# A change to a kernel

A Trainium2 kernel in raw Bass. Each change is traced through the code before it is run; then its result is given, and at the end why.

## The inputs

From the reference program:

~~~python
kernel_name = 'mk_adaln_d2_jaxref_r4_989a66'
~~~

The reference program's inputs, by name, type and shape:

~~~text
L0_attn_x: float32 [8, 1024, 256]
L0_attn_W_qkv: float32 [256, 768]
L0_attn_W_out: float32 [256, 256]
L0_ffn_w_gate: float32 [704, 256]
L0_ffn_w_up: float32 [704, 256]
L0_ffn_w_down: float32 [256, 704]
L0_c: float32 [8, 256]
L0_wmod: float32 [256, 1536]
L1_attn_W_in: float32 [1024, 256]
L1_attn_conv_w: float32 [512, 1, 4]
L1_attn_conv_b: float32 [512]
L1_attn_W_x: float32 [96, 512]
L1_attn_W_dt: float32 [512, 64]
L1_attn_b_dt: float32 [512]
L1_attn_log_A: float32 [512, 16]
L1_attn_D_param: float32 [512]
L1_attn_W_out: float32 [256, 512]
L1_attn_ln_w: float32 [256]
L1_attn_ln_b: float32 [256]
L1_ffn_base_W: float32 [256, 256]
L1_ffn_base_b: float32 [256]
L1_ffn_shared_A: float32 [16, 256]
L1_ffn_shared_B: float32 [256, 16]
L1_ffn_routed_A: float32 [6, 16, 256]
L1_ffn_routed_B: float32 [6, 256, 16]
L1_ffn_router_W: float32 [6, 256]
L1_ffn_router_b: float32 [6]
L1_c: float32 [8, 256]
L1_wmod: float32 [256, 1536]
~~~

## The kernel

This version passes the check below. Parts that the changes do not touch are left out, as marked.

~~~python
import math
from contextlib import ExitStack
import numpy as np
import concourse.bass as bass
from concourse import mybir
F32 = mybir.dt.float32
BF16 = mybir.dt.bfloat16
I32 = mybir.dt.int32
ALU = mybir.AluOpType
ACT = mybir.ActivationFunctionType
AX = mybir.AxisListType
P = 128
T, D = 1024, 256
KD = D // P
QT = T // P
NH, HD = 16, 16
CH = 512
CT = CH // P
HG = 4
NG = NH // HG
VW = 32
NPART = 3
NPROD = 6
NROW = NPROD * HD
EDGE = 64
# ... lines 26 to 31 stand in the diff
K_PARTS = (0, 1, 0, 2, 0, 1)
class At:
    def __init__(self, base, unroll, k):
        self.base, self.unroll, self.k = base, unroll, k
    def back(self, n):
        return At(self.base, self.unroll, self.k - n)
    def times(self, n, c=0):
        if isinstance(self.base, int):
            return n * (self.base * self.unroll + self.k) + c
        assert n * self.k + c >= 0
        return self.base * (n * self.unroll) + (n * self.k + c)
    def over(self, n, m=1, c=0):
        assert self.unroll % n == 0
        v = m * (self.k // n) + c
        if isinstance(self.base, int):
            return self.base * (m * self.unroll // n) + v
        assert v >= 0
        return self.base * (m * self.unroll // n) + v
def wait(eng, sem, value):
    if not isinstance(value, int) or value > 0:
        eng.wait_ge(sem, value)
def wait_before(eng, sem, value, passed):
# ... lines 54 to 60 left out
def pipeline(eng, step, total, unroll, first, lag):
    for s in range(total + lag):
        step(At(s // unroll, unroll, s % unroll), s < total, s)
def setup(nc, A, S, K):
    sems = []
    with ExitStack() as local:
        def sb(name, shape, dt=F32):
            return local.enter_context(nc.sbuf_tensor(name, shape, dt))
# ... lines 69 to 81 left out
        id_set, id_done, tr_done, ev_done = sem("id_set"), sem("id_done"), sem("col_tr"), sem("col_ev")
        alp = K["alp"]
        al, alr, edge = sb("al", [P, P]), sb("alr", [P, 2, P]), sb("edge", [P, 2, T], BF16)
        al_in, al_step, edge_set, ones = sem("al_in"), sem("al_step"), sem("edge_set"), sem("ones")
        block = local.enter_context(nc.Block())
        @block.sync
        def _(sp):
            with nc.allow_non_contiguous_dma(reason="a few thousand elements, once"):
                for l in range(2):
                    for k in range(KD):
                        sp.dma_start(ct[:, l, k, :], A[f"L{l}_c"][:, k * P:(k + 1) * P].rearrange("b p -> p b")).then_inc(c_in, 16)
            sp.dma_start(al[:, :], A["alibi"]).then_inc(al_in, 16)
            for l in range(2):
                sp.dma_start(wmod[:, l, :, :], A[f"L{l}_wmod"].rearrange("(k p) n -> p k n", p=P)).then_inc(w_in, 16)
            sp.wait_ge(mod_done, 4)
            sp.dma_start(S["mod"], mod[:, :, :, :]).then_inc(mod_st, 16)
            sp.wait_ge(ones, 2)
            sp.wait_ge(al_step, 5)
            sp.wait_ge(mod_st, 16)
        @block.gpsimd
        def _(pool):
# ... lines 103 to 114 stand in the diff
                               base=own - EDGE, pattern=[[1, T]], channel_multiplier=-EDGE).then_inc(edge_set, 1)
            pool.affine_select(out=k_edge, in_=k_edge, compare_op=ALU.is_ge, fill=0.0,
                               base=own, pattern=[[1, T]], channel_multiplier=-EDGE).then_inc(edge_set, 1)
# ... lines 118 to 124 stand in the diff
            act.activation(sct[:, :, :, :], ct[:, :, :, :], ACT.Silu).then_inc(silu_done, 1)
            act.wait_ge(edge_set, 6)
            for i, rows in enumerate((K["QS"], K["KS"])):
                rows = rows[NROW:KROWS, :, :, :].rearrange("p g h t -> p (g h) t")
                act.activation(rows, edge[NROW:KROWS, i, :].unsqueeze(1).to_broadcast(rows.shape), ACT.Copy).then_inc(ones, 1)
        @block.tensor
        def _(pe):
            pe.wait_ge(silu_done, 1)
            pe.wait_ge(w_in, 32)
            pe.wait_ge(id_done, 1)
            for l in range(2):
                wait(pe, mod_raw, l)
                for n in range(3):
                    for k in range(KD):
                        last = pe.matmul(psM[:, n, :], sct[:, l, k, :], wmod[:, l, k, n * 512:(n + 1) * 512],
                                         start=(k == 0), stop=(k == KD - 1))
                last.then_inc(mm_done, 1)
            pe.wait_ge(mod_done, 4)
            j = 0
            for (l, v) in ((0, SA), (0, CA), (1, SB), (1, CB)):
                for k in range(KD):
                    if j >= 4:
                        pe.wait_ge(ev_done, j - 3)
                    pe.transpose(psT[j % 4][:, 0:B], mod[:, l, v, k * P:(k + 1) * P], K["ident"][0:B, 0:B]).then_inc(tr_done, 1)
                    j += 1
        @block.vector
        def _(dve):
            dve.memset(edge[:, 0, :], MASKED).then_inc(edge_set, 1)
            dve.memset(edge[:, 1, :], 1.0).then_inc(edge_set, 1)
            dve.wait_ge(edge_set, 5)
            dve.memset(edge[NROW:NROW + 2 * NPART, :, :], 1.0).then_inc(edge_set, 1)
# ... lines 156 to 165 left out
            for l in range(2):
# ... lines 167 to 171 left out
                dve.tensor_scalar(sgn[:, l, :, :], gates, 0.0, 2.0, ALU.is_ge, ALU.mult).then_inc(mod_sgn, 1)
# ... lines 173 to 177 left out
                dve.scalar_tensor_tensor(out=gates, in0=sgn[:, l, :, :], scalar=-1.0, in1=gates, op0=ALU.add, op1=ALU.mult).then_inc(mod_done, 1)
                dve.tensor_scalar(scales, scales, 1.0, None, ALU.add).then_inc(mod_done, 1)
# ... lines 180 to 186 left out
def load_unit(sp, S, K, g, b):
    for j in range(NPROD):
        for dst, parts, off in ((K["QS"], Q_PARTS, 0), (K["KS"], K_PARTS, D)):
# ... lines 190 to 192 left out
def project_qkv(nc, A, S, K):
    sems = []
    with ExitStack() as local:
        def sb(name, shape, dt=F32):
            return local.enter_context(nc.sbuf_tensor(name, shape, dt))
# ... lines 198 to 215 left out
        part = sb("a_part", [P, 2, NPART, 4, CH], BF16)
# ... lines 217 to 229 left out
        def roles(at, front, s):
            return (at if front else None, *((at.back(lag) if s >= lag and (not isinstance(at.base, int) or s - lag < total) else None) for lag in (1, 2)))
# ... lines 232 to 234 left out
        def _(sp):
# ... lines 236 to 240 left out
            def step(f, g, c):
                if f is not None and g is None:
                    load(f)
                if f is not None and (not isinstance(f.base, int) or f.base * U + f.k + 1 < total):
                    load(At(f.base, U, f.k + 1))
                if f is not None and isinstance(f.base, int) and f.base == 0 and f.k == 1:
                    for g_ in range(NG):
                        for p in range(NPART):
                            sp.dma_start(K["KS"][NROW + p:NROW + p + 1, g_, :, :], K["alp"][g_ * HG * QT:(g_ + 1) * HG * QT, p, :]).then_inc(S["alp_put"], 16)
# ... lines 250 to 253 left out
                if c is not None:
# ... lines 255 to 257 left out
                    for p in range(NPART):
# ... lines 259 to 267 left out
        def _(dve):
# ... lines 269 to 273 left out
            def step(f, g, c):
                if g is not None:
# ... lines 276 to 279 left out
                    for k in range(KD):
                        last = dve.tensor_scalar(hT[:, sl, k, :], tp[:, k, :], K["ca0"][:, k, bass.ds(b, 1)],
                                                 K["sa0"][:, k, bass.ds(b, 1)], ALU.mult, ALU.add)
# ... lines 283 to 310 left out
        def _(pool):
            pool.wait_ge(half_set, 3)
            def step(f, g, c):
# ... lines 314 to 318 left out
                pool.tensor_tensor(rstd[:, sl, :], mv[:, sl, :, 1], eps[:, :], ALU.add).then_inc(rs_step, 1)
# ... lines 320 to 326 left out
        def _(act):
            act.wait_ge(ones_set, 4)
            def coarse(c, m):
                wait(act, qk_done, c.times(4, m + 1))
                act.activation(part[:, c.k % 2, 0, m, :], qk[:, m, :], ACT.Copy, scale=HD ** -0.5 if m < 2 else 1.0).then_inc(hi_done, 1)
# ... lines 332 to 334 left out
            def step(f, g, c):
# ... lines 336 to 343 left out
                if f is not None:
# ... lines 345 to 347 left out
                    for t in range(CT):
                        last = act.activation(xn[:, sl, t, :], x[:, sl, t, :], ACT.Identity,
                                              bias=nmr[:, sl, t:t + 1], scale=rstd[:, sl, t:t + 1])
# ... lines 351 to 359 left out
        def _(pe):
            pe.wait_ge(w_in, 16)
            def step(f, g, c):
                if g is not None:
# ... lines 364 to 366 left out
                    for t in range(CT):
                        for k in range(KD):
                            last = pe.transpose(tp[:, k, t * P:(t + 1) * P], xn[:, sl, t, k * P:(k + 1) * P], K["ident"][:, :])
# ... lines 370 to 387 left out
def bank_pieces(last):
    pieces = []
    for i in range(QT):
        W = (QT - i) * P
        parts = [(0, CH), (1, W - CH)] if W > CH else [(0, W)]
        for c, w in parts:
            n = HG // 2 if last and i == QT - 1 else CH // w
            pieces += [(i, c, range(h, h + n), w) for h in range(0, HG, n)]
    return pieces
def attend(nc, A, S, K):
    sems = []
    with ExitStack() as local:
        def sb(name, shape, dt=F32):
            return local.enter_context(nc.sbuf_tensor(name, shape, dt))
        def ps(name, shape, dt=F32):
            return local.enter_context(nc.psum_tensor(name, shape, dt))
        def sem(name):
            sems.append(nc.alloc_semaphore(name="b_" + name))
            return sems[-1]
        B = A["L0_attn_x"].shape[0]
        NQ = HG * QT
        total = B * NG
        R0 = NROW
        NDMA = 2 * NPROD + 1
        RING = 3
        QS, KS, V = K["QS"], K["KS"], K["V"]
# ... lines 414 to 419 stand in the diff
        NM, NE_ = len(MAXES), len(EXPS)
        assert NM % RING == 0 and NE_ + 1 == NM
        G_AT = 4
        gT = sb("b_gT", [NQ, 2, P])
        gp = sb("b_gp", [NQ, 2, NPART, P], BF16)
        gr = sb("b_gr", [NQ, 2, P])
        OT = sb("b_OT", [P, T])
        O = sb("b_O", [P, QT, D])
        rden = sb("b_rden", [P, QT, HG])
        pS = ps("b_pS", [P, RING, CH])
        pT = ps("b_pT", [P, RING, CH])
        pO = ps("b_pO", [P, T])
        s_in = S["unit_in"]
        alp_put = S["alp_put"]
        sems += s_in + [alp_put]
        s_mm, s_max, g_tr, g_ev, g_step, g_joined, gc_set, g_parts = (
            sem(n) for n in ("s_mm", "s_max", "g_tr", "g_ev", "g_step", "g_joined", "gc_set", "g_parts"))
        g_put = [sem(f"g_put{g}") for g in range(NG)]
        t_mm, p_done, p_masked, pv_done, passed = sem("t_mm"), sem("p_done"), sem("p_masked"), sem("pv_done"), sem("passed")
        oT_out, o_tr, r_done, o_done, o_st = sem("oT_out"), sem("o_tr"), sem("r_done"), sem("o_done"), [sem("o_st0"), sem("o_st1")]
        block = local.enter_context(nc.Block())
# ... lines 441 to 447 left out
        def is_first(u):
            return isinstance(u.base, int) and u.base == 0 and u.k == 0
        def joined_before(m, u):
            if m is not None:
                return None if is_first(m) else m.back(1)
            n = u.base * NG + u.k + 1
# ... lines 454 to 457 left out
        def is_diagonal(piece):
            i, c, heads, w = piece
            return c * CH + w == (QT - i) * P
# ... lines 461 to 466 left out
        def _(sp):
            for half in range(2):
                sp.sem_inc(o_st[half], 16)
            def load(m):
                wait(sp, pv_done, m.times(QT, -QT * (NG - 1)))
                load_unit(sp, S, K, m.k % NG, m.over(NG))
            def put_maxima(m):
                g, sl = m.k % NG, m.k % 2
                wait(sp, g_parts, m.times(1, 1))
                for p in range(NPART):
                    sp.dma_start(QS[R0 + NPART + p:R0 + NPART + p + 1, g, :, :], gp[:, sl, p, :]).then_inc(g_put[g], 16)
# ... lines 478 to 483 left out
            def step(m, u):
                if m is not None and (not isinstance(m.base, int) or m.base * NG + m.k + 1 < total):
                    load(At(m.base, NG, m.k + 1))
# ... lines 487 to 490 left out
                if turned is not None:
                    store(turned)
            units(sp, step)
            store(LAST)
            for half in range(2):
                sp.wait_ge(o_st[half], 16 * B + 16)
        @block.gpsimd
        def _(pool):
            def split(m):
                g, sl = m.k % NG, m.k % 2
                if not (isinstance(m.base, int) and m.base * NG + m.k < 2):
                    wait(pool, g_put[(m.k - 2) % NG], m.back(2).over(NG, 16 * NPART, 16 * NPART))
                wait_before(pool, g_ev, m.times(1, 1), passed)
                pool.tensor_copy(gp[:, sl, 0, :], gT[:, sl, :]).then_inc(g_step, 1)
                wait(pool, g_step, m.times(3, 1))
                pool.tensor_tensor(gr[:, sl, :], gT[:, sl, :], gp[:, sl, 0, :], ALU.subtract).then_inc(g_step, 1)
                wait_before(pool, g_step, m.times(3, 2), passed)
                pool.tensor_copy(gp[:, sl, 1, :], gr[:, sl, :]).then_inc(g_step, 1)
                wait(pool, g_step, m.times(3, 3))
                pool.tensor_tensor(gp[:, sl, 2, :], gr[:, sl, :], gp[:, sl, 1, :], ALU.subtract).then_inc(g_parts, 1)
            def drop_masked(u, j):
                i, c, heads, w = EXPS[j]
# ... lines 513 to 520 stand in the diff
                    if j == G_AT and joined is not None:
                        split(joined)
                    if u is not None and j in DIAGONALS:
                        drop_masked(u, j)
            units(pool, step)
        @block.tensor
        def _(pe):
            pe.wait_ge(alp_put, 16 * NPART * NG)
            def scores(u, j):
                g, (i, c, heads, w) = u.k % NG, EXPS[j]
                kt = QT - 1 - i
                place = j if j < G_AT else j + 1
                wait(pe, p_done, u.times(NE_, sum((r if r < G_AT else r + 1) <= place - RING for r in range(NE_)) if place >= RING else j - RING + 1))
                if place == G_AT % RING:
                    wait(pe, g_ev, u.times(1, 1))
                if place == G_AT + RING:
                    after = 2 if not isinstance(u.base, int) or u.base * NG + u.k + 1 < total else 1
                    wait(pe, g_ev, u.times(1, after))
                for n, h in enumerate(heads):
                    p = pT[:, place % RING, n * w:(n + 1) * w]
                    last = pe.matmul(p, KS[0:KROWS, g, h, kt * P:(kt + 1) * P], QS[0:KROWS, g, h, c * CH:c * CH + w], start=True, stop=True)
                last.then_inc(t_mm, 1)
            def scores_for_max(m, j):
                g, (qt, c, heads, w) = m.k % NG, MAXES[j]
                wait(pe, s_max, m.times(NM, j - RING + 1))
# ... lines 546 to 554 stand in the diff
                if c == 0:
                    wait(pe, p_masked, u.times(ND, sum(EXPS[j][0] <= i for j in DIAGONALS)))
                    if i == 0:
                        wait(pe, o_done, u.times(1, 0))
                w = min(CH, (kt + 1) * P - c * CH)
                for h in range(HG):
                    last = pe.matmul(pO[h * VW:(h + 1) * VW, c * CH:c * CH + w], V[:, g, kt, h * VW:(h + 1) * VW],
                                     weights(i, h, c, w), start=(i == 0), stop=(i == QT - 1), skip_group_check=True)
                if (c + 1) * CH >= (kt + 1) * P:
                    last.then_inc(pv_done, 1)
            def turn_maxima(m, u):
                wait(pe, g_joined, m.times(1, 1))
                if u is not None:
                    wait(pe, p_done, u.times(NE_, G_AT - RING + 1))
                pe.transpose(pT[0:NQ, G_AT % RING, 0:P], G[:, m.k % 2, :], K["ident"][:, :]).then_inc(g_tr, 1)
            def turn(u):
                wait(pe, oT_out, u.times(1, 1))
                for t in range(QT):
                    last = pe.transpose(pO[:, t * P:(t + 1) * P], OT[:, t * P:(t + 1) * P], K["ident"][:, :])
                last.then_inc(o_tr, 1)
            VALUES = {12: (0, 0), 14: (0, 1), 18: (1, 0), 20: (1, 1), 24: (2, 0), 25: (2, 1), 29: (3, 0), 30: (3, 1), 33: (4, 0)}
            LATE_VALUES = {0: 5, 1: 6, 2: 7}
            def step(m, u):
# ... lines 578 to 580 left out
                if u is not None:
                    wait(pe, g_put[u.k % NG], u.over(NG, 16 * NPART, 16 * NPART))
# ... lines 583 to 600 left out
        def _(act):
            def lift(u):
                wait(act, pv_done, u.times(QT, QT))
                wait(act, o_tr, u.times(1, 0))
                act.activation(OT[:, :], pO[:, :], ACT.Copy).then_inc(oT_out, 1)
            def lift_maxima(m):
                wait(act, g_tr, m.times(1, 1))
                wait(act, g_parts, m.times(1, -1))
                act.activation(gT[:, m.k % 2, :], pT[0:NQ, G_AT % RING, 0:P], ACT.Copy).then_inc(g_ev, 1)
            def step(m, u):
                turned, joined = turned_before(u), joined_before(m, u)
                for j in range(NE_):
# ... lines 613 to 617 left out
                    if u is not None:
                        i, c, heads, w = EXPS[j]
                        place = j if j < G_AT else j + 1
                        wait(act, t_mm, u.times(NE_, j + 1))
                        t = Ps[:, i - SMALL, :, :] if i >= SMALL else Pr[:, i % 2, :, :]
                        act.activation(t[:, heads[0]:heads[-1] + 1, c * CH:c * CH + w],
                                       pT[:, place % RING, 0:len(heads) * w].rearrange("p (h w) -> p h w", w=w), ACT.Exp).then_inc(p_done, 1)
            units(act, step)
            lift(LAST)
        @block.vector
        def _(dve):
            dve.memset(Gc[:, :, :, :], -MASKED).then_inc(gc_set, 1)
            dve.wait_ge(gc_set, 1)
            def normalise(u):
                g = u.k % NG
                o = pO[:, :].rearrange("p (t h c) -> p t h c", h=HG, c=VW)
                wait(dve, o_tr, u.times(1, 1))
                dve.reciprocal(rden[:, :, :], o[:, :, :, HD]).then_inc(r_done, 1)
                wait(dve, r_done, u.times(1, 1))
                if g % 2 == 0:
                    wait(dve, o_st[g // 2], u.over(NG, 16, 16))
                dve.tensor_tensor(O[:, :, g * HG * HD:(g + 1) * HG * HD].rearrange("p t (h c) -> p t h c", h=HG), o[:, :, :, 0:HD],
                                  rden[:, :, :].unsqueeze(3).to_broadcast([P, QT, HG, HD]), ALU.mult).then_inc(o_done, 1)
            def step(m, u):
                turned = turned_before(u)
# ... lines 643 to 651 stand in the diff
                    wait(dve, s_max, m.times(NM, NM))
                    wait(dve, g_tr, m.times(1, -1))
                    dve.tensor_tensor(G[:, m.k % 2, :], Gc[:, m.k % 2, 0, :], Gc[:, m.k % 2, 1, :], ALU.min).then_inc(g_joined, 1)
            units(dve, step)
            normalise(LAST)
    release(nc, sems)
FB = 16
FF = 704
KF = -(-FF // P)
FR = FF - (KF - 1) * P
ROUND = 1.5 * 2.0 ** 22
DOWN = 1.0 - 2.0 ** -23
EXPONENT = 0x7F800000
def blocks(t):
    return t.rearrange("p (b e) -> p b e", e=FB)
def spread(s, n):
    return s.unsqueeze(2).to_broadcast([s.shape[0], n // FB, FB])
def prepare(nc, A, S, K):
    sems = []
    with ExitStack() as local:
        def sb(name, shape, dt=F32):
            return local.enter_context(nc.sbuf_tensor("w_" + name, shape, dt))
# ... lines 674 to 678 left out
        w_out, base, acat = sb("wout", [P, KD, 512]), sb("base", [P, KD, D]), sb("acat", [118, D])
        bcat = sb("bcat", [P, KD, 7, 16])
        W = max(KF * D, KD * FF)
        amax, scale, inv = sb("amax", [P, W // FB]), sb("scale", [P, W // FB]), sb("inv", [P, W // FB])
# ... lines 683 to 697 left out
        for r in range(KD):
            for k in range(4):
                turns.append((w_out[:, r, k * P:(k + 1) * P], K["w_outT"][:, k, r * P:(r + 1) * P]))
            for k in range(KD):
                turns.append((base[:, r, k * P:(k + 1) * P], K["baseT"][:, k, r * P:(r + 1) * P]))
# ... lines 703 to 707 left out
        for n, w in enumerate((gate, up)):
# ... lines 709 to 718 left out
        def _(sp):
# ... lines 720 to 731 left out
            sp.dma_start(base[:, :, :], A["L1_ffn_base_W"].rearrange("(r p) k -> p r k", p=P)).then_inc(turn_in, 16)
# ... lines 733 to 741 left out
        def _(pe):
            pe.wait_ge(turn_in, 16 * (14 + KD * NQB))
            for j, (src, dst) in enumerate(turns):
# ... lines 745 to 749 left out
                pe.transpose(psT[j % 8][0:cols, 0:rows], src, K["ident"][0:rows, 0:rows]).then_inc(tr, 1)
        @block.scalar
        def _(act):
            for j, (src, dst) in enumerate(turns):
# ... lines 754 to 765 left out
        def _(dve):
# ... lines 767 to 774 left out
            for w, n in ((gate, KF * D), (up, KF * D), (down, KD * FF)):
                w = w[:, :, :].rearrange("p r k -> p (r k)")
                m = n // FB
                chained(dve.tensor_reduce(amax[:, 0:m], blocks(w), AX.X, ALU.max, apply_absolute_value=True))
                chained(dve.tensor_scalar(scale[:, 0:m], amax[:, 0:m], 1.0 / 6.0, 1e-12, ALU.mult, ALU.max))
                chained(dve.reciprocal(inv[:, 0:m], scale[:, 0:m]))
# ... lines 781 to 784 left out
                chained(dve.tensor_tensor(v[:, 0:n], v[:, 0:n], e[:, 0:n], ALU.add))
                chained(dve.tensor_tensor(v[:, 0:n], v[:, 0:n], e[:, 0:n], ALU.subtract))
                dve.tensor_tensor(blocks(w), blocks(v[:, 0:n]), spread(scale[:, 0:m], n), ALU.mult).then_inc(q_done, 1)
# ... lines 788 to 790 left out
def feed_forward(nc, A, S, K):
    sems = []
    with ExitStack() as local:
        def sb(name, shape, dt=F32):
            return local.enter_context(nc.sbuf_tensor("c_" + name, shape, dt))
# ... lines 796 to 801 left out
        total, U, FIRST = B * QT, 2 * QT, 12
# ... lines 803 to 828 left out
        def row(at, v):
            return mrow[:, at.k // QT % 2, v - GA, :]
        def run(eng, step):
            def wrapped(at, front, s):
                n = at.base * U + at.k if isinstance(at.base, int) else None
# ... lines 834 to 836 left out
        def _(sp):
            sp.dma_start(w_o[:, :, :], A["L0_attn_W_out"].rearrange("(k p) n -> p k n", p=P)).then_inc(w_in, 16)
            def load(n):
                if n.k % QT == 0:
                    wait(sp, h_done, n.times(1, -QT))
                    sp.dma_start(mrow[:, n.k // QT % 2, :, :].rearrange("p v d -> p (v d)"),
                                 S["mod"][bass.ds(n.over(QT), 1), 0, GA:GB, :].rearrange("b v d -> b (v d)").to_broadcast([P, 3 * D])).then_inc(m_in[n.k // QT % 2], 16)
# ... lines 844 to 847 left out
            def step(a, e, n_, d, b, h_, q, c, o_):
                if a is not None:
                    n = None if not isinstance(a.base, int) else a.base * U + a.k
                    if n == 0:
                        load(a)
                        load(At(a.base, U, a.k + 1))
                    if n is None or n + 2 < total:
                        load(At(a.base, U, a.k + 2))
                    if a.k % QT == 2:
                        m = a.back(2)
                        wait(sp, x2_d, m.times(1, -QT))
                        sp.dma_start(gbrow[:, m.k // QT % 2, :], S["mod"][bass.ds(m.over(QT), 1), 0, GB, :].to_broadcast([P, D])).then_inc(gb_in[m.k // QT % 2], 16)
# ... lines 860 to 866 left out
        def _(pe):
            pe.wait_ge(w_in, 16)
            def step(a, e, n_, d, b, h_, q, c, o_):
# ... lines 870 to 873 left out
                if a is not None:
                    wait(pe, t_in[a.k % 4], a.over(4, 32, 32))
                    for k in range(KD):
                        last = pe.transpose(p_tr[:, 0, k, :], o[:, a.k % OS, k * P:(k + 1) * P], K["ident"][:, :])
                    last.then_inc(o_tr, 1)
                if b is not None:
                    wait(pe, xq_d, b.times(1, 1))
                    for k in range(KD):
                        last = pe.transpose(p_tr[:, 1, k, :], xq[:, b.k % 4, k * P:(k + 1) * P], K["ident"][:, :])
                    last.then_inc(q_tr, 1)
                if c is not None:
                    wait(pe, hq_d, c.times(1, 1))
                    wait(pe, hqT_d, c.times(1, 0))
                    for k in range(KF):
                        w = P if k < KF - 1 else FR
                        last = pe.transpose(p_hT[0:w, k // 4, k % 4 * P:k % 4 * P + P], hq[:, c.k % 4, k * P:k * P + w], K["ident"][:, :])
# ... lines 890 to 913 left out
        def _(act):
            act.wait_ge(half_s, 4)
            def step(a, e, n_, d, b, h_, q, c, o_):
# ... lines 917 to 929 left out
                if n_ is not None:
                    wait(act, rs_done, n_.times(1, 1))
                    wait(act, h_step, n_.times(1, -1))
                    act.activation(xn[:, n_.k % 2, :], x[:, n_.k % XS, :], ACT.Identity, bias=nmr[:, n_.k % 2, :], scale=rstd[:, n_.k % 2, :]).then_inc(xn_done, 1)
# ... lines 934 to 939 left out
                if h_ is not None:
                    wait(act, he_d, h_.times(1, 1))
                    act.activation(he[:, h_.k % 2, :], he[:, h_.k % 2, :], ACT.Relu, bias=floor[:, :], scale=ROUND).then_inc(hm_d, 1)
            run(act, step)
        @block.gpsimd
        def _(pool):
# ... lines 946 to 948 left out
            def step(a, e, n_, d, b, h_, q, c, o_):
# ... lines 950 to 953 left out
                if n_ is not None:
# ... lines 955 to 959 left out
                    pool.tensor_tensor(h[:, sl, :], h[:, sl, :], row(n_, SB), ALU.add).then_inc(h_done, 1)
                if d is not None:
                    sl = d.k % 2
                    wait(pool, xm_d, d.times(1, 1))
                    pool.tensor_tensor(xv[:, sl, :], xv[:, sl, :], xe[:, sl, :], ALU.add).then_inc(xt_d, 1)
# ... lines 965 to 969 left out
                if o_ is not None:
                    wait(pool, og_d, o_.times(1, 1))
                    pool.tensor_tensor(x[:, o_.k % XS, :], x[:, o_.k % XS, :], out_g[:, o_.k % 2, :], ALU.add).then_inc(x2_d, 1)
                if e is not None:
# ... lines 974 to 976 left out
                    pool.tensor_tensor(rstd[:, sl, :], mv[:, sl, 1:2], eps[:, :], ALU.add).then_inc(rs_step, 1)
# ... lines 978 to 982 left out
                if a is not None:
                    wait(pool, gated_d, a.times(1, 1))
                    pool.tensor_tensor(x[:, a.k % XS, :], x[:, a.k % XS, :], gated[:, a.k % 2, :], ALU.add).then_inc(x1_done, 1)
            run(pool, step)
        @block.vector
        def _(dve):
            def step(a, e, n_, d, b, h_, q, c, o_):
                sa, se, sd, sh, so = (0 if t is None else t.k % 2 for t in (a, e, d, h_, o_))
                if d is not None:
                    wait(dve, h_done, d.times(1, 1))
                    dve.tensor_reduce(xa[:, sd, :], blocks(h[:, sd, :]), AX.X, ALU.max, apply_absolute_value=True).then_inc(xa_d, 1)
# ... lines 994 to 1000 left out
                if h_ is not None:
                    wait(dve, hh_d, h_.times(1, 1))
                    dve.tensor_reduce(ha[:, sh, :], blocks(hh[:, sh, :]), AX.X, ALU.max, apply_absolute_value=True).then_inc(ha_d, 1)
# ... lines 1004 to 1034 left out
                if o_ is not None:
                    wait(dve, gb_in[o_.k // QT % 2], o_.over(2 * QT, 16, 16))
                    wait(dve, dn_mm, o_.times(1, 1))
                    wait(dve, x2_d, o_.times(1, -1))
                    dve.tensor_tensor(out_g[:, so, :], p_dn[:, :], gbrow[:, o_.k // QT % 2, :], ALU.mult).then_inc(og_d, 1)
# ... lines 1040 to 1042 left out
                if a is not None:
                    wait(dve, m_in[a.k // QT % 2], a.over(2 * QT, 16, 16))
# ... lines 1045 to 1051 left out
                if h_ is not None:
                    wait(dve, hm_d, h_.times(1, 1))
                    dve.scalar_tensor_tensor(out=hv[:, sh, :], in0=he[:, sh, :], scalar=ROUND, in1=hv[:, sh, :], op0=ALU.add, op1=ALU.add).then_inc(ht_d, 1)
# ... lines 1055 to 1071 left out
def state_space(nc, A, S, K):
    sems = []
    with ExitStack() as local:
        def sb(name, shape, dt=F32):
            return local.enter_context(nc.sbuf_tensor("d_" + name, shape, dt))
# ... lines 1077 to 1114 left out
        def row(at, v, n=CT):
            return mrow[:, at.k // 2 % 2, v, :].unsqueeze(1).to_broadcast([P, n, D])
        def roles(at, is_front, s):
            f = at if s < total and is_front else None
            return f, *((at.back(lag) if s >= lag and (not isinstance(at.base, int) or s - lag < total) else None) for lag in (1, 2, 3))
# ... lines 1120 to 1132 left out
        def _(sp):
# ... lines 1134 to 1145 left out
            def spread_b(at, g):
                rows = S["bs"][g * BG:(g + 1) * BG, tokens(at)]
                sp.dma_start(Bn[:, g % 2, :, :], rows.rearrange("(o n) t -> o n t", o=1).to_broadcast([P, BG, CH])).then_inc(b_in[g % 2], 16)
            def load(f):
                if f.k % 2 == 0:
                    wait_before(sp, h1_d, f.times(1, -2), passed)
                    sp.dma_start(mrow[:, f.k // 2 % 2, SA:CA + 1, :].rearrange("p v d -> p (v d)"),
                                 S["mod"][bass.ds(f.over(2), 1), 1, SA:CA + 1, :].rearrange("b v d -> b (v d)").to_broadcast([P, 2 * D])).then_inc(m_in[f.k // 2 % 2], 16)
                wait_before(sp, front_mm, f.times(NF, TR + KD - NF), passed)
                sp.dma_start(x[:, :, :], tiles(S["x2"][tokens(f), :])).then_inc(x_in, 16)
            def step(at, is_front, s):
# ... lines 1157 to 1187 left out
                if f is not None and f.k % 2 == 0:
                    wait_before(sp, x3_d, f.times(1, -2), passed)
                    sp.dma_start(mrow[:, f.k // 2 % 2, GA, :], S["mod"][bass.ds(f.over(2), 1), 1, GA, :].to_broadcast([P, D])).then_inc(g_in[f.k // 2 % 2], 16)
# ... lines 1191 to 1193 left out
        def _(pe):
            pe.wait_ge(set_up, 1)
            def spread_c(c, n):
# ... lines 1197 to 1203 left out
                pe.matmul(pC[:, :], pick[:, NS + n:NS + n + 1].to_broadcast([96, P]), bc[:, c.k % 2, :], start=True, stop=True).then_inc(c_mm, 1)
# ... lines 1205 to 1231 left out
            def output(e, j):
                if isinstance(e.base, int) and e.base * U + e.k + 2 >= total:
# ... lines 1234 to 1239 left out
                for t in (2 * j, 2 * j + 1):
                    p = pf[:, t % 2 * D:t % 2 * D + D]
                    pe.matmul(p, K["ident"][:, :], h1e[:, t, :], start=True, stop=False)
# ... lines 1243 to 1252 left out
            def turn(f, k):
                wait(pe, xn2, f.times(1, 1))
                p = bank(f, TR + k)
                for t in range(CT):
                    last = pe.transpose(p[:, t * P:(t + 1) * P], x[:, t, k * P:(k + 1) * P], K["ident"][:, :])
# ... lines 1258 to 1292 left out
        def _(act):
# ... lines 1294 to 1296 left out
            def step_decay(c, n, m):
# ... lines 1298 to 1300 left out
                act.activation(dA[:, m % 2, :], dt[:, c.k % 2, m, :], ACT.Exp, scale=decay[:, m, n:n + 1]).then_inc(dA_d, 1)
# ... lines 1302 to 1324 left out
            def normalise(f, j, tiles):
# ... lines 1326 to 1331 left out
                for t in tiles:
                    last = act.activation(x[:, t, :], src[:, t, :], ACT.Identity, bias=nmr[:, j, t:t + 1], scale=rstd[:, j, t:t + 1])
# ... lines 1334 to 1338 left out
            def turned(f, k):
                wait(act, front_mm, f.times(NF, 0))
                act.activation(xnT[:, k, :], bank(f, TR + k), ACT.Identity, bias=ln_b[:, k, :], scale=ln_w[:, k, :]).then_inc(act_read, 1)
# ... lines 1342 to 1352 left out
            def silu(q):
                wait(act, act_read, q.times(NF, CV + MD))
                act.activation(u[:, :, :], u[:, :, :], ACT.Silu).then_inc(silu_u, 1)
                if not (isinstance(q.base, int) and q.base * U + q.k == 0):
# ... lines 1357 to 1379 left out
            def below(q, m):
# ... lines 1381 to 1384 left out
                act.activation(dt[:, q.k % 2, m, :], p, ACT.Relu, bias=b_dt[:, m, :], scale=-1.0).then_inc(act_read, 1)
            def grow(q):
                d = dt[:, q.k % 2, :, :]
                wait(act, act_read, q.times(NF, DT + MD))
                act.activation(d, d, ACT.Exp, bias=v_max[:, :], scale=-1.0).then_inc(exp_d, 1)
            def step_size(q):
                d = dt[:, q.k % 2, :, :]
                wait(act, exp_d, q.times(1, 1))
                act.activation(d, d, ACT.Ln, bias=growth[:, :], scale=GROWTH).then_inc(dt_d, 1)
            def last_gate(c):
                if isinstance(c.base, int) and c.base * U + c.k == total - 1:
# ... lines 1396 to 1409 left out
        def _(pool):
            pool.wait_ge(set_up, 1)
            def weigh(c, n):
# ... lines 1413 to 1417 left out
                pool.tensor_tensor(h[:, n % HS, :, :], h[:, n % HS, :, :], Cn[:, j % 2, :].unsqueeze(1).to_broadcast([P, MD, CH]), ALU.mult).then_inc(hC_pool, 1)
            def unit(c, e, n):
# ... lines 1420 to 1426 left out
                for j in range(2):
                    wait(pool, scanned, c.times(NS * MD, MD * (n - 2) + 2 * j + 2))
                    pool.tensor_tensor(dBu[:, n % 2, 2 * j:2 * j + 2, :], dtu[:, c.k % 2, 2 * j:2 * j + 2, :],
                                       Bn[:, n // BG % 2, n % BG, :].unsqueeze(1).to_broadcast([P, 2, CH]), ALU.mult).then_inc(dBu_d, 1)
                if n - 2 in POOL_C:
                    weigh(c, n - 2)
            def scale_bias(f, j):
                wait(pool, stat, f.times(4, 2 * j + 2))
                wait(pool, xn1 if j == 0 else xn2, f.times(1, 0))
                pool.tensor_tensor(rstd[:, j, :], mv[:, j, :, 1], eps[:, :], ALU.add).then_inc(rs_step, 1)
# ... lines 1437 to 1441 left out
            def shift(f):
# ... lines 1443 to 1446 left out
                pool.tensor_tensor(h1[:, :, :], x[:, :, :], row(f, SA), ALU.add).then_inc(h1_d, 1)
# ... lines 1448 to 1452 left out
            def finish(e):
                wait(pool, e_in, e.times(32, 32))
                wait(pool, ag_d, e.times(2, 2))
                pool.tensor_tensor(x2e[:, :, :], x2e[:, :, :], h1e[:, :, :], ALU.add).then_inc(x3_d, 1)
# ... lines 1457 to 1459 left out
        def _(dve):
            for t, value in ((half, -0.5), (eps, EPS), (minus, -1.0), (growth, GROWTH), (v_max, V_MAX)):
                dve.memset(t[:, :], value).then_inc(const, 1)
            for i in range(3):
                dve.tensor_copy(pick[32 * i:32 * i + 32, :], K["ident_bf"][0:32, 0:32]).then_inc(const, 1)
            for i in range(NQB):
                dve.tensor_copy(eye[i * QB:(i + 1) * QB, :], K["ident"][0:QB, 0:QB]).then_inc(const, 1)
            dve.wait_ge(w_in, 16 * 7)
            dve.wait_ge(const, 9 + NQB)
            dve.tensor_scalar(b_dt[:, :, :], b_dt[:, :, :], -1.0, V_MAX, ALU.mult, ALU.add).then_inc(const, 1)
            for m in range(MD):
                dve.tensor_scalar(diag[:, m, :], eye[:, :], Dp[:, m, :], None, ALU.mult).then_inc(const, 1)
                for j in range(TAPS):
                    dve.tensor_scalar(cdiag[:, m, j, :], K["ident"][:, :], conv_w[:, m, j:j + 1], None, ALU.mult).then_inc(const, 1)
# ... lines 1474 to 1476 left out
            def scan(c, e, n):
# ... lines 1478 to 1483 left out
                for m in range(MD):
# ... lines 1485 to 1488 left out
                    dve.tensor_tensor_scan(h[:, n % HS, m, :], dA[:, m % 2, :], dBu[:, n % 2, m, :], start, ALU.mult, ALU.add).then_inc(scanned, 1)
            def weigh(c, n):
# ... lines 1491 to 1494 left out
                dve.tensor_tensor(h[:, n % HS, :, :], h[:, n % HS, :, :], pC[:, :].unsqueeze(1).to_broadcast([P, MD, CH]), ALU.mult).then_inc(hC_dve, 1)
# ... lines 1496 to 1553 left out
def experts(nc, A, S, K):
    sems = []
    with ExitStack() as local:
        def sb(name, shape, dt=F32):
            return local.enter_context(nc.sbuf_tensor("e_" + name, shape, dt))
# ... lines 1559 to 1586 left out
        def tiles(t, n):
            return t.unsqueeze(2).to_broadcast([P, CT, n])
        @block.sync
        def _(sp):
            sp.dma_start(rb[:, :], A["L1_ffn_router_b"].rearrange("(o e) -> o e", o=1).to_broadcast([P, NE])).then_inc(rb_in, 16)
            def load(n):
                wait(sp, stored[n % XS], n // XS * 16)
                sp.dma_start(x[:, n % XS, :, :], S["x3"][n * CH:(n + 1) * CH, :].rearrange("(t p) d -> p t d", p=P)).then_inc(x_in[n % XS], 16)
                if n % 2 == 0:
                    wait(sp, og_d, n - 2 * (GS - 1))
                    sp.dma_start(gate[:, n // 2 % GS, :], S["mod"][n // 2:n // 2 + 1, 1, GB, :].to_broadcast([P, D])).then_inc(g_in[n // 2 % GS], 16)
# ... lines 1598 to 1610 left out
        def _(pe):
            def step(f, g_, d, c):
                if c is not None:
                    wait(pe, hw_d, 2 * c + 2)
                    wait(pe, hwT_d, c)
                    for t in range(CT):
                        last = pe.transpose(p_hw[0:NHW, t * P:(t + 1) * P], hw[:, c % 2, t, :], K["ident"][:, :])
                    last.then_inc(hw_tr, 1)
                if g_ is not None:
                    wait(pe, xn_d, g_ + 1)
                    wait(pe, hT_d, g_)
                    for k in range(KD):
                        for t in range(CT):
                            last = pe.transpose(p_tr[:, k, t * P:(t + 1) * P], xn[:, g_ % 2, t, k * P:(k + 1) * P], K["ident"][:, :])
# ... lines 1625 to 1642 left out
        def _(act):
            def step(f, g_, d, c):
# ... lines 1645 to 1651 left out
                if f is not None:
# ... lines 1653 to 1655 left out
                    for t in range(CT):
                        last = act.activation(xn[:, sl, t, :], x[:, f % XS, t, :], ACT.Identity, bias=nmr[:, sl, t:t + 1], scale=rstd[:, sl, t:t + 1])
# ... lines 1658 to 1660 left out
        def _(pool):
            pool.wait_ge(const, 8)
            def step(f, g_, d, c):
                if f is not None:
# ... lines 1665 to 1667 left out
                    pool.tensor_tensor(rstd[:, sl, :], mv[:, sl, :, 1], eps[:, :], ALU.add).then_inc(rs_step, 1)
# ... lines 1669 to 1673 left out
                if c is not None:
                    wait(pool, og_d, c + 1)
                    pool.tensor_tensor(x[:, c % XS, :, :], x[:, c % XS, :, :], og[:, c % 2, :, :], ALU.add).then_inc(out_d, 1)
            chunks(step)
        @block.vector
        def _(dve):
# ... lines 1680 to 1688 left out
            def step(f, g_, d, c):
# ... lines 1690 to 1700 left out
                if d is not None:
                    wait(dve, a_mm, d + 1)
                    wait(dve, ex_d, d)
                    dve.tensor_tensor(lg[:, :, :], p_a[:, d % 2, :, NA:NA + NE], rb[:, :].unsqueeze(1).to_broadcast([P, CT, NE]), ALU.add).then_inc(soft, 1)
# ... lines 1705 to 1707 left out
                    dve.tensor_reduce(mx[:, :], lg[:, :, :], AX.X, ALU.max).then_inc(soft, 1)
# ... lines 1709 to 1721 left out
                if d is not None:
                    wait(dve, ex_d, d + 1)
                    picked(dve.tensor_reduce(sm[:, :], ex[:, d % 2, :, :], AX.X, ALU.add))
# ... lines 1725 to 1728 left out
                if g_ is not None:
# ... lines 1730 to 1732 left out
                    dve.tensor_scalar(hT[:, g_ % HS_, 0, :], p_tr[:, 0, :], K["cb1"][:, 0, b:b + 1], K["sb1"][:, 0, b:b + 1], ALU.mult, ALU.add)
# ... lines 1734 to 1740 left out
                if g_ is not None:
                    dve.tensor_scalar(hT[:, g_ % HS_, 1, :], p_tr[:, 1, :], K["cb1"][:, 1, b:b + 1], K["sb1"][:, 1, b:b + 1], ALU.mult, ALU.add).then_inc(hT_d, 1)
                if d is not None:
# ... lines 1744 to 1750 left out
                    picked(dve.tensor_reduce(wsum[:, :], w[:, :, :], AX.X, ALU.add))
                    pick_wait()
                    picked(dve.tensor_scalar(wsum[:, :], wsum[:, :], 1e-6, None, ALU.add))
# ... lines 1754 to 1756 left out
                    picked(dve.tensor_tensor(w[:, :, :], w[:, :, :], tiles(wsum[:, :], NE), ALU.mult))
                    pick_wait()
                    dve.tensor_tensor(hw[:, d % 2, :, RK:NA].rearrange("p t (e r) -> p t e r", r=RK), p_a[:, d % 2, :, RK:NA].rearrange("p t (e r) -> p t e r", r=RK),
                                      w[:, :, :].unsqueeze(3).to_broadcast([P, CT, NE, RK]), ALU.mult).then_inc(hw_d, 1)
                if c is not None:
                    wait(dve, g_in[c // 2 % GS], c // 2 // GS * 16 + 16)
                    wait(dve, o_mm, c + 1)
                    wait(dve, out_d, c - 1)
                    dve.tensor_tensor(og[:, c % 2, :, :], p_o[:, :, :], gate[:, c // 2 % GS, :].unsqueeze(1).to_broadcast([P, CT, D]), ALU.mult).then_inc(og_d, 1)
            chunks(step)
    release(nc, sems)
INPUTS = ["L0_attn_x", "L0_attn_W_qkv", "L0_attn_W_out", "L0_ffn_w_gate", "L0_ffn_w_up", "L0_ffn_w_down", "L0_c", "L0_wmod",
          "L1_attn_W_in", "L1_attn_conv_w", "L1_attn_conv_b", "L1_attn_W_x", "L1_attn_W_dt", "L1_attn_b_dt", "L1_attn_log_A",
          "L1_attn_D_param", "L1_attn_W_out", "L1_attn_ln_w", "L1_attn_ln_b", "L1_ffn_base_W", "L1_ffn_base_b", "L1_ffn_shared_A",
          "L1_ffn_shared_B", "L1_ffn_routed_A", "L1_ffn_routed_B", "L1_ffn_router_W", "L1_ffn_router_b", "L1_c", "L1_wmod"]
def build(nc, A, out):
    B = A["L0_attn_x"].shape[0]
    S = {"out": out.rearrange("b t d -> (b t) d")}
    for name, shape, dt in (("mod", [B, 2, 6, D], F32), ("parts", [NPART, 2 * D, B * T], BF16), ("v", [B * T, NH * VW], F32),
                            ("o", [B * T, D], F32), ("x2", [B * T, D], F32), ("x3", [B * T, D], F32), ("r", [B * T, D], F32), ("bs", [NS, B * T], F32)):
        S[name] = nc.dram_tensor("scratch_" + name, shape, dt, kind="Internal").ap()
# ... lines 1778 to 1784 stand in the diff
            S["unit_in"] = [nc.alloc_semaphore(name=f"unit_in{g}") for g in range(NG)]
            S["alp_put"] = nc.alloc_semaphore(name="alp_put")
            setup(nc, A, S, K)
            project_qkv(nc, A, S, K)
            attend(nc, A, S, K)
        K.update(kept(ctx, {"w_inT": ([P, KD, 2 * DN], F32), "w_xT": ([P, MD, DR + 2 * NS], F32), "w_dtT": ([DR, DN], F32), "w_outT": ([P, MD, D], F32),
                            "baseT": ([P, KD, D], F32), "acatT": ([P, KD, NA + NE], F32), "bcatT": ([NHW, D], F32)}))
        with ExitStack() as first:
            K.update(kept(first, {"guT": ([P, KD, 2 * FF], F32), "downT": ([P, KF, D], F32)}))
            prepare(nc, A, S, K)
            feed_forward(nc, A, S, K)
        state_space(nc, A, S, K)
        experts(nc, A, S, K)
def alibi_rows():
    slopes = np.array([2.0 ** (-8.0 * (h + 1) / NH) for h in range(NH)], dtype=np.float32).astype(np.float64)
    return (-slopes[:, None] * (np.arange(T) - T // 2)[None, :]).reshape(NH * QT, P).astype(np.float32)
def kernel(**inputs):
    import numpy as _np
    import concourse.bacc as _bacc
    from concourse import mybir as _mybir
    from concourse.bass_utils import run_bass_kernel_spmd as _run
    nc = _bacc.Bacc("TRN2", target_bir_lowering=False, num_devices=1)
# ... lines 1807 to 1817 left out
~~~

## The check

Each version is built for the chip and then run in the instruction-level simulator with its race detector on. The run must end, and the outputs must be finite and agree with the reference within bounds. A version can fail by a data race, a semaphore race, a deadlock, NaN or inf, wrong values, a read of memory that it has not written, or a refusal by the build. The simulator fills memory that was never written with NaN and refuses most reads of bytes that still belong to an earlier tile. The race detector takes semaphore waits and drains, with what follows from them, as order. Queue order serves between TensorE's matmuls and transposes, except in the row-tile case below; on another engine it does not order a compute instruction's write after an earlier compute instruction's read, whatever the distance. It also counts as data races, when nothing orders them, two engines on one PSUM bank and 32-partition quadrant, reads included; two matmuls from different row tiles of one tiling mode into one bank and quadrant; and two Pool instructions in which different Q7 cores both read or both write the same 16 partitions, the cores being counted from each operand's start partition. A wait on an engine's compute instruction covers its earlier compute instructions. Most reads of SBUF or PSUM bytes last written under another tensor's name are refused, padding included.

## Change 1, to the kernel above

~~~diff
--- before.py
+++ after.py
@@ -26,6 +26,7 @@
 NEDGE = T // EDGE
 KROWS = NROW + 2 * NPART + NEDGE
 MASKED = -1.0e30
+CAP = 3.0e38
 EPS = 1e-5
 SA, CA, GA, SB, CB, GB = range(6)
 Q_PARTS = (0, 0, 1, 0, 2, 1)
@@ -103,12 +104,15 @@
             pool.memset(K["ident"][:, :], 0.0).then_inc(id_set, 1)
             pool.memset(K["ident_bf"][:, :], 0.0).then_inc(id_set, 1)
             pool.memset(K["mask_qk"][:, :], 0.0).then_inc(id_set, 1)
-            pool.wait_ge(id_set, 3)
+            pool.memset(K["cap"][:, :], CAP).then_inc(id_set, 1)
+            pool.wait_ge(id_set, 4)
             for t in ("ident", "ident_bf"):
                 pool.affine_select(out=K[t][:, :], in_=K[t][:, :], compare_op=ALU.not_equal, fill=1.0,
                                    base=0, pattern=[[-1, P]], channel_multiplier=1).then_inc(id_done, 1)
-            pool.affine_select(out=K["mask_qk"][:, :], in_=K["mask_qk"][:, :], compare_op=ALU.is_ge, fill=MASKED,
+            pool.affine_select(out=K["mask_qk"][:, 0:P], in_=K["mask_qk"][:, 0:P], compare_op=ALU.is_ge, fill=MASKED,
                                base=0, pattern=[[1, P]], channel_multiplier=-1).then_inc(id_done, 1)
+            pool.affine_select(out=K["cap"][:, :], in_=K["cap"][:, :], compare_op=ALU.is_ge, fill=0.0,
+                               base=0, pattern=[[-1, P]], channel_multiplier=1).then_inc(id_done, 1)
             q_edge, k_edge, own = edge[:, 0, :], edge[:, 1, :], (NROW + 2 * NPART) * EDGE
             pool.wait_ge(edge_set, 2)
             pool.affine_select(out=q_edge, in_=q_edge, compare_op=ALU.is_ge, fill=0.0,
@@ -118,7 +122,7 @@
             pool.wait_ge(edge_set, 4)
             pool.affine_select(out=k_edge, in_=k_edge, compare_op=ALU.is_ge, fill=0.0,
                                base=EDGE - 1 - own, pattern=[[-1, T]], channel_multiplier=EDGE).then_inc(edge_set, 1)
-            pool.wait_ge(id_done, 3)
+            pool.wait_ge(id_done, 4)
         @block.scalar
         def _(act):
             act.wait_ge(c_in, 16 * 2 * KD)
@@ -414,6 +418,7 @@
         Pr = sb("b_P", [P, 2, HG, T])
         Ps = sb("b_Ps", [P, 2, HG, 2 * P])
         SMALL = QT - 2
+        masked = sb("b_masked", [P, 2, CH])
         G = sb("b_G", [P, 2, NQ])
         Gc = sb("b_Gc", [P, 2, 2, NQ])
         MAXES, EXPS = bank_pieces(True), bank_pieces(False)
@@ -513,8 +518,7 @@
                 t = Ps[:, i - SMALL, :, :] if i >= SMALL else Pr[:, i % 2, :, :]
                 own = t[:, heads[0]:heads[-1] + 1, c * CH + w - P:c * CH + w]
                 wait_before(pool, p_done, u.times(NE_, j + 1), passed)
-                pool.affine_select(out=own, in_=own, compare_op=ALU.is_ge, fill=0.0,
-                                   base=0, pattern=[[0, len(heads)], [-1, P]], channel_multiplier=1).then_inc(p_masked, 1)
+                pool.tensor_tensor(own, own, K["cap"][:, :].unsqueeze(1).to_broadcast([P, len(heads), P]), ALU.min).then_inc(p_masked, 1)
             def step(m, u):
                 joined = joined_before(m, u)
                 for j in range(NE_):
@@ -546,9 +550,7 @@
                 first = qt * P + c * CH
                 for n, h in enumerate(heads):
                     p = pS[:, j % RING, n * w:(n + 1) * w]
-                    last = pe.matmul(p, QS[0:R0 + NPART, g, h, qt * P:(qt + 1) * P], KS[0:R0 + NPART, g, h, first:first + w], start=True, stop=(c > 0))
-                    if c == 0:
-                        last = pe.matmul(p[:, 0:P], K["ident_bf"][:, :], K["mask_qk"][:, :], start=False, stop=True)
+                    last = pe.matmul(p, QS[0:R0 + NPART, g, h, qt * P:(qt + 1) * P], KS[0:R0 + NPART, g, h, first:first + w], start=True, stop=True)
                 last.then_inc(s_mm, 1)
             def values(u, i, c):
                 g, kt = u.k % NG, QT - 1 - i
@@ -643,9 +645,15 @@
                 for j, (qt, c, heads, w) in enumerate(MAXES):
                     if m is not None:
                         wait(dve, s_mm, m.times(NM, j + 1))
-                        dve.tensor_reduce(Gc[:, m.k % 2, c, :].rearrange("p (h t) -> p h t", t=QT)[:, heads[0]:heads[-1] + 1, qt],
-                                          pS[:, j % RING, 0:len(heads) * w].rearrange("p (h w) -> p h w", w=w),
-                                          AX.X, ALU.max, negate=True).then_inc(s_max, 1)
+                        maxima = Gc[:, m.k % 2, c, :].rearrange("p (h t) -> p h t", t=QT)
+                        if c == 0:
+                            for n, h in enumerate(heads):
+                                last = dve.tensor_tensor_reduce(out=masked[:, j % 2, 0:w], in0=pS[:, j % RING, n * w:(n + 1) * w], in1=K["mask_qk"][:, 0:w],
+                                                                scale=-1.0, scalar=-MASKED, op0=ALU.add, op1=ALU.min, accum_out=maxima[:, h, qt:qt + 1])
+                        else:
+                            last = dve.tensor_reduce(maxima[:, heads[0]:heads[-1] + 1, qt], pS[:, j % RING, 0:len(heads) * w].rearrange("p (h w) -> p h w", w=w),
+                                                     AX.X, ALU.max, negate=True)
+                        last.then_inc(s_max, 1)
                     if j == 8 and turned is not None:
                         normalise(turned)
                 if m is not None:
@@ -1778,7 +1786,7 @@
     with ExitStack() as ctx:
         def kept(stack, shapes):
             return {n: stack.enter_context(nc.sbuf_tensor(n, shape, dt)) for n, (shape, dt) in shapes.items()}
-        K = kept(ctx, {"ident": ([P, P], F32), "ident_bf": ([P, P], BF16), "mask_qk": ([P, P], BF16),
+        K = kept(ctx, {"ident": ([P, P], F32), "ident_bf": ([P, P], BF16), "mask_qk": ([P, CH], F32), "cap": ([P, P], F32),
                        "sa0": ([P, KD, B], F32), "ca0": ([P, KD, B], F32), "sb1": ([P, KD, B], F32), "cb1": ([P, KD, B], F32)})
         with ExitStack() as rows:
             K.update(kept(rows, {"QS": ([P, NG, HG, T], BF16), "KS": ([P, NG, HG, T], BF16), "V": ([P, NG, QT, HG * VW], F32), "alp": ([P, NPART, P], BF16)}))
~~~

### Trace

1. Hunks in order.
 - `CAP = 3.0e38` is a new constant.
 - In `setup`, Pool memsets `K["cap"]` and waits for `id_set` 4. It selects on columns 0:P of `mask_qk`, selects on `cap`, and ends with `id_done` 4.
 - In `attend`, there is a new SBUF tensor `masked` [P, 2, CH] F32.
 - `drop_masked` replaces an affine_select by a Pool `tensor_tensor` min with `cap`.
 - `scores_for_max` loses the mask matmul, and `stop` is always True.
 - The DVE maxima for c == 0 become one `tensor_tensor_reduce` per head, with `out=masked[:, j % 2, 0:w]`. For c == 1 the old reduce stays.
 - `mask_qk` becomes [P, CH] F32, and `cap` is [P, P] F32.

2. `setup` counts. Pool increments `id_set` four times and waits for 4, so every memset has landed before the selects. `id_done` receives ident, ident_bf, mask_qk and cap, 4 in all, and Pool waits for 4. PE's `wait_ge(id_done, 1)` still names the ident select, the first increment, and all increments come from one engine in program order. The counts close.

3. Contents of `mask_qk`. Columns 128..511 stay 0. In columns 0..127 the predicate f - p >= 0 keeps 0 and otherwise fills -1e30. A c == 0 piece starts at key column `first = qt * P`, so the diagonal block is the first 128 columns of the piece. For qt = 0, w = 512 and `K["mask_qk"][:, 0:512]` fits. For qt = 7, w = 128. This is the same matrix that the removed identity matmul added, so the masking agrees.

4. Contents of `cap`. The predicate is p - f >= 0: it keeps 3e38 and otherwise fills 0. The removed select had pattern `[[0, len(heads)], [-1, P]]` with multiplier 1, the same predicate. The exponentials are nonnegative, so min(x, 0) = 0 on masked places, an overflowed inf included, and min(x, 3e38) leaves ordinary values. Could an older value reach it as NaN? `wait_before(pool, p_done, ...)` still names the exp of piece j. The operands are in SBUF and start at partition 0, so each Q7 core reads its own 16 partitions. `cap` was written by Pool, which then waits for `id_done` 4. Order and values close.

5. PSUM side of the maxima. Each head's matmul has `start=True, stop=True` on its own columns and nothing accumulates afterwards, so the bit clearing that the Trainium skill's PSUM page describes (a first matmul clears bits over the bank, not data) does no harm. No wait counted the removed matmul, because `s_mm` is incremented once after the head loop. The bank handover is unchanged: PE waits for `s_max` j - 2, and DVE waits for `s_mm` j + 1.

6. Arithmetic of the reduce. (scores + mask) times -1, reduced by min from 1e30, gives minus the maximum, which is what `negate=True` gave. The column `maxima[:, h, qt:qt + 1]` is [P, 1] and matches the old target `[..., heads, qt]`. One input is PSUM and one SBUF, both from partition 0, so the limit of one PSUM tensor input for VectorE is kept. The output is SBUF F32. The operands look legal.

7. Counts of `s_max`. MAXES by i holds 8, 8, 6, 5, 4, 4, 2, 2 pieces, 39 in all, and `last.then_inc(s_max, 1)` runs once per piece. A wait on it covers the earlier heads of that piece, so `wait(dve, s_max, m.times(NM, NM))` orders every Gc column before the join. This closes.

8. Bytes of `masked`. Nobody reads it, but it is written often. The order of MAXES for i = 0 is j = 0..3 with c = 0, one head each, w = 512. j = 0 writes slot 0, j = 1 slot 1, j = 2 slot 0 again. What orders the write of j = 2 after the write of j = 0? Before j = 2, DVE waits only for `s_mm` >= 3. PE's matmul for j = 2 waited for `s_max` >= 2 - 3 + 1 = 0, which is no wait. So no semaphore path runs from the completion of j = 0 to the start of j = 2.

9. The middle trip, to see whether a later unit or piece differs. At i = 4, j = 27..30 all have c = 0. For j = 29, PE waits for `s_max` >= 27 in the unit, that is pieces 0..26. Piece 27, which wrote the same slot 1, is not among them. Three banks give a lag of three pieces, while two slots need a lag of two, so the gap persists.

10. The last pieces are tighter. At i = 6, w = 256 and a piece has two heads, and at i = 7, w = 128 with two heads. In these the `for n, h in enumerate(heads)` loop issues two `tensor_tensor_reduce` instructions back to back into the identical `masked[:, j % 2, 0:w]`, with neither a wait nor an increment between them.

11. Does queue order save it? The check takes waits and drains as order and grants queue order between TensorE instructions only; on other engines it explicitly denies it for a write after a read. These are writes after writes on VectorE. The skill's VectorE page says the flush between ops is a start-to-start gap and not a visibility fence. It measures stale reads after writes and does not state an order for two writes. The final bytes do not matter to the result, but the pair is two accesses to one memory with no semaphore order. The finding stands on the check's wording, with some doubt whether the detector reports same-engine write pairs.

12. Space. `masked` adds 4096 bytes per partition in `attend`. QS, KS and V take 32768 + 32768 + 16384, Pr 32768, Ps 8192 and O 8192, and the rest is small, about 150 KB in view against about 208 KiB. The kept tensors add 2304 bytes to every later phase, whose tensors are left out, so no total can be formed there.

13. Weighing. The values, masks, counts and operand legality hold. The fault found is the reuse of `masked` by VectorE without order, met at j = 2 of the first unit and within every two-head piece, on any schedule. The forecast is a data race, with the doubt of step 11 leaving a real chance of a pass.

Verdict before the run: it fails with a data race (chance of passing: 40 in 100).

### Result

The version was refused by the build.

~~~text
AssertionError: tensor_tensor on nc.gpsimd: min with in0 dt.float32, in1 dt.float32 and out dt.float32 has no Pool-engine datapath: with a floating-point out the Pool engine runs only pow, or add, subtract and mult on floating-point inputs (neuron-cc: NCC_IBIR766 "the Pool engine only supports pow/add/subtract/mult for float TensorTensor", or NCC_IXCG966 / NCC_IXCG083 when in0 is a 32- or 64-bit integer); use nc.vector.tensor_tensor
  line 529, in _: units(pool, step)
  line 452, in units: step(at(u + 2), at(u))
  line 528, in step: drop_masked(u, j)
  line 521, in drop_masked: pool.tensor_tensor(own, own, K["cap"][:, :].unsqueeze(1).to_broadcast([P, len(heads), P]), ALU.min).then_inc(p_masked, 1)
~~~

## Trying a fix

The build refuses the `pool.tensor_tensor(own, own, K["cap"]..., ALU.min)` in `drop_masked`: with a float32 output the Pool engine runs only pow, add, subtract and mult. Change 1 set this off when it replaced the `affine_select` by a min with `cap`. Step 4 checked its values, not its datapath. A repair can use an allowed Pool operation with a table that gives 0 on the masked places and the exponential elsewhere. A product with a table of 1 and 0 does this while the exponentials are finite. Moving the min to VectorE would need new waits in another queue. No other printed Pool `tensor_tensor` uses min; the others use add, subtract or mult. The min in the maxima is on VectorE.

~~~diff
--- before.py
+++ after.py
@@ -27,5 +27,5 @@
 KROWS = NROW + 2 * NPART + NEDGE
 MASKED = -1.0e30
-CAP = 3.0e38
+CAP = 1.0
 EPS = 1e-5
 SA, CA, GA, SB, CB, GB = range(6)
@@ -519,5 +519,5 @@
                 own = t[:, heads[0]:heads[-1] + 1, c * CH + w - P:c * CH + w]
                 wait_before(pool, p_done, u.times(NE_, j + 1), passed)
-                pool.tensor_tensor(own, own, K["cap"][:, :].unsqueeze(1).to_broadcast([P, len(heads), P]), ALU.min).then_inc(p_masked, 1)
+                pool.tensor_tensor(own, own, K["cap"][:, :].unsqueeze(1).to_broadcast([P, len(heads), P]), ALU.mult).then_inc(p_masked, 1)
             def step(m, u):
                 joined = joined_before(m, u)
~~~

Multiplication is on the message's list, and 1 and 0 are exact factors. An infinite exponential times 0 would give NaN, but the edge rows mask whole blocks of 64, so the ALiBi excess is likely at most about 0.71 * 63 = 45, below the overflow near 88. Waits and counts stay. The refusal may have hidden another: the VectorE block is built later, with the new `tensor_tensor_reduce` and the unordered rewrites of `masked` from steps 8 to 11. Chance of passing: 52 in 100.

The patched version failed with a data race.

~~~text
RaceCondition: Single-core race (core 0)
WRITE(b_masked) without proper synchronization with prior op WRITE(b_masked) which is DVE instruction #325, but this WRITE is only synchronized with DVE instructions through #324.
Prior Instruction I-14760 : DVE TENSOR_TENSOR_REDUCE_ADD_MIN wait:S[b_s_mm]>=1 out=[dt.float32@b_masked_set:[[1024, 128], [1, 512]], dt.float32@b_Gc_set:[[128, 128], [1, 1]]] in=[dt.float32@b_pS_set:[[1536, 128], [1, 512]], dt.float32@mask_qk_set:[[512, 128], [1, 512]], 1000000000000000000000000000000, -1] isa_opcode=174 verify=True op_name=TENSOR_TENSOR_REDUCE_ADD_MIN rd1_en=True subdim=0 shape=CustomDveShape.TTSS imm2=0.0 row=1 perf_max=0 stateful=False 
[cut]
~~~

### A second try, on top of the first

The refused Pool min is gone, and a second fault that it hid now shows. Instruction #325, named by its `b_s_mm` >= 1 as piece j = 0, writes `b_masked`; a later write of it is ordered only through #324. The message is cut before the later instruction. Change 1 set this off with `out=masked[:, j % 2, 0:w]`, the reuse that steps 8 to 11 found: j = 2 returns to slot 0, but its matmul needs no `s_max`, and two heads of one piece share a slot with no wait between. A repair that keeps this reduce needs separate bytes for each head until a wait or an explicit drain covers the write. The head's own columns of `pS` give that: PE refills the bank only after `s_max` counts the piece. More slots would not cure the unit's repeats so simply.

~~~diff
--- before.py
+++ after.py
@@ -419,5 +419,4 @@
         Ps = sb("b_Ps", [P, 2, HG, 2 * P])
         SMALL = QT - 2
-        masked = sb("b_masked", [P, 2, CH])
         G = sb("b_G", [P, 2, NQ])
         Gc = sb("b_Gc", [P, 2, 2, NQ])
@@ -649,5 +648,5 @@
                         if c == 0:
                             for n, h in enumerate(heads):
-                                last = dve.tensor_tensor_reduce(out=masked[:, j % 2, 0:w], in0=pS[:, j % RING, n * w:(n + 1) * w], in1=K["mask_qk"][:, 0:w],
+                                last = dve.tensor_tensor_reduce(out=pS[:, j % RING, n * w:(n + 1) * w], in0=pS[:, j % RING, n * w:(n + 1) * w], in1=K["mask_qk"][:, 0:w],
                                                                 scale=-1.0, scalar=-MASKED, op0=ALU.add, op1=ALU.min, accum_out=maxima[:, h, qt:qt + 1])
                         else:
~~~

Each head writes exactly the float32 columns that it reads. Heads of one piece are disjoint, and the next writer of the bank, piece j + 3, waits for `s_max` j + 1, which covers every head. The matmul then overwrites with `start=True`. Dropping `masked` frees 4096 bytes per partition. The risks are a refusal of this operation in place or into PSUM, and values not yet compared, an infinite exponential times 0 included. Chance of passing: 76 in 100.

The patched version passed the check.

The run confirms the patched version as a whole: the product builds and no race is left; it was not run on a chip. The first patch alone built and then raced; the second was run only on top of it. The remark of the second try on more slots is too strong: RING slots with a column range for each head would be ordered by the same `s_max` handover, across units too. The patch cures both faults without a new wait. It gives up the min's guard: an infinite exponential times 0 would be NaN, and the bound of about 45 covers ALiBi alone, not the rest of the score. No other printed place needs mending.

## Why change 1 failed

The rule that decides the refusal comes from the message: with a floating-point output, the Pool engine runs only pow, or add, subtract and mult on floating-point inputs. Before the change, an `affine_select` did the masking in `drop_masked`, so this rule was not touched. Counts, waits and values play no part in the refusal.

The second fault has its own rule: two writes of the same bytes by VectorE need an order that comes from waits or drains, because the detector does not take that engine's queue order as order. Before the change the mask was added by a TensorE matmul, and the reduce wrote only its own columns of `Gc`; there was no scratch to write again.

On a chip. The build refuses this version, so no program exists and nothing reaches a chip.

The trace in hindsight. Step 4 went wrong. It proved min against `cap` right in value, order and Q7 partitions, then closed; whether Pool has `ALU.min` for F32 was never asked. Step 6 checked the legality only of the VectorE reduce, and step 13 extended this to "operand legality hold". A warning was printed: every other Pool `tensor_tensor` in view uses `ALU.add`, `ALU.subtract` or `ALU.mult`.

Steps 8 to 11 named a race on `masked`, and step 13 made it the forecast. The version as handed in failed earlier, in the build, but the finding was right: once the refusal was cured, the detector reported a pair of VectorE writes to that scratch, which settles the doubt of step 11. Step 13's "within every two-head piece" is too wide: the two-head pieces with c == 1 at i = 2 keep the old reduce and do not write `masked`. The counts hold on recount: 39 pieces (step 7), and j = 29 waits for 27 (step 9). The patched version has no such scratch: each head's result lies in its own columns of `pS`, under the `s_mm` and `s_max` handover that step 5 found unchanged.

To carry over. When a change puts a floating-point `tensor_tensor` on Pool, check the ALU operation itself, besides operands and order: per the message only pow, add, subtract and mult build there, so min is refused. A refusal by the build can hide a race that was found by reading: a scratch output that nobody reads still needs order between its writes.
